# A change to a kernel

A Trainium2 kernel in raw Bass. Each change is traced through the code before it is run; then its result is given, and at the end why.

## The inputs

From the reference program:

~~~python
kernel_name = 'mk_perceiver_d1_seqx_r2_522e7c'
~~~

The reference program's inputs, by name, type and shape:

~~~text
x: float32 [1, 256, 512]
ctx_1024: float32 [1, 25088, 512]
L0_xattn_Wq: float32 [512, 512]
L0_xattn_Wk: float32 [512, 512]
L0_xattn_Wv: float32 [512, 512]
L0_xattn_gq: float32 [32]
L0_xattn_bq: float32 [32]
L0_xattn_gk: float32 [32]
L0_xattn_bk: float32 [32]
L0_xattn_Wp: float32 [512, 512]
L0_xattn_bp: float32 [512]
L0_attn_qkv_w: float32 [512, 1536]
L0_attn_qkv_b: float32 [1536]
L0_attn_out_w: float32 [512, 512]
L0_attn_out_b: float32 [512]
L0_ffn_ln_g: float32 [512]
L0_ffn_ln_b: float32 [512]
L0_ffn_router_w: float32 [512, 8]
L0_ffn_up_W: float32 [8, 512, 2048]
L0_ffn_up_b: float32 [8, 2048]
L0_ffn_down_W: float32 [8, 2048, 512]
L0_ffn_down_b: float32 [8, 512]
L0_ffn_spec0_W: float32 [2, 2048, 2048]
L0_ffn_spec0_b: float32 [2, 2048]
L0_ffn_ln0_g: float32 [2, 2048]
L0_ffn_ln0_b: float32 [2, 2048]
L0_ffn_spec1a_W: float32 [2, 2048, 1024]
L0_ffn_spec1a_b: float32 [2, 1024]
L0_ffn_spec1b_W: float32 [2, 1024, 2048]
L0_ffn_spec1b_b: float32 [2, 2048]
L0_ffn_ln1_g: float32 [2, 2048]
L0_ffn_ln1_b: float32 [2, 2048]
L0_ffn_spec2_W: float32 [2, 2048, 2048]
L0_ffn_spec2_b: float32 [2, 2048]
~~~

## The kernel

This version passes the check below. Parts that the changes do not touch are left out, as marked.

~~~python
from contextlib import ExitStack
import concourse.bass as bass
from concourse import mybir
TOK, C, H, D = 256, 512, 16, 32
NK = 25088
P = 128
TT, CT = TOK // P, C // P
KT = NK // P
HG = P // D
NG = H // HG
# ... lines 11 to 16 stand in the diff
LAYERS = [
    ("up0", "gelu", 4, "xn", "h1", 0),
    ("up1", "gelu", 4, "xn", "h2", 1),
    ("spec0", "norm", 16, "h1", "pre", 0),
    ("spec1a", "gelu", 16, "h2", "h1", 1),
    ("spec1b", "norm", 8, "h1", "pre", 1),
    ("down0", "down", 16, "h2", "y", 0),
    ("up2", "gelu", 4, "xn", "h1", 2),
    ("spec2", "gelu", 16, "h1", "h2", 2),
    ("down2", "down", 16, "h2", "y", 2),
    ("up3", "gelu", 4, "xn", "h2", 3),
# ... lines 28 to 36 left out
LAST_READER = {"up0": ("down1", 1), "up1": ("down3", 1), "spec1a": ("spec0", 0), "norm spec0": ("spec1a", 0),
               "up2": ("spec1b", 0), "spec2": ("down0", 0), "norm spec1b": ("spec2", 0), "up3": ("down2", 0)}
# ... lines 39 to 53 left out
CHUNK_BASE, FILL_BASE, EARLY_BASE, STAGE_BASE = {}, {}, {}, {}
# ... lines 55 to 62 left out
SOURCE = {"spec0": "up0", "spec1a": "up1", "spec1b": "spec1a", "spec2": "up2",
          "down0": "spec0", "down1": "spec1b", "down2": "spec2", "down3": "up3"}
COLS, BIAS_COLS = {}, 0
# ... lines 66 to 72 left out
def perceiver_block(nc, a, out, NKT=KT):
    f32, f32r = mybir.dt.float32, mybir.dt.float32r
    ALU, ACT, AX = mybir.AluOpType, mybir.ActivationFunctionType, mybir.AxisListType.X
    nq = (NKT - 4) // UNROLL
    life = ExitStack()
    with life:
        def sb(name, shape, dt=f32, scope=life):
            return scope.enter_context(nc.sbuf_tensor(name, shape, dt))
        def ps(name, shape, scope):
            return scope.enter_context(nc.psum_tensor(name, shape, f32))
# ... lines 83 to 85 left out
        def once(name):
            if name not in named:
                named[name] = sem(name)
            return named[name]
# ... lines 90 to 104 left out
        for i in range(WR):
            if i == WR // 2:
                late_slots = ExitStack()
                qkv_w = sb("qkv_w", [P, CT, 3 * C], f32, late_slots)
                wp = sb("wp", [P, CT, C], f32, late_slots)
# ... lines 110 to 114 left out
        xn = sb("x_norm", [P, TT, C])
        ident = sb("ident", [P, P])
        neg_half = sb("neg_half", [P, 1])
        stat = sb("stat", [P, 4, 32])
        row_stat = sb("row_stat", [P, TT, 6])
        row_mean = sb("row_mean", [P, TT, 2])
# ... lines 121 to 124 left out
        rows = sb("bias_rows", [P, 5, C], f32, early)
        out_w = sb("out_w", [P, CT, C], f32, early)
        lnv = sb("ln_rows", [P, 2, C], f32, early)
        attn = ExitStack()
        raw = [sb(f"ctx_raw{i}", [P, CT, P], f32, attn) for i in range(4)]
        ctx_hi = [sb(f"ctx_hi{i}", [P, CT, P], f32r, attn) for i in range(2)]
        ctx_lo = [sb(f"ctx_lo{i}", [P, CT, P], f32r, attn) for i in range(2)]
        wk_hi = sb("wk_hi", [P, CT, C], f32r, attn)
        wk_lo = sb("wk_lo", [P, CT, C], f32r, attn)
        wv_hi = sb("wv_hi", [P, CT, C], f32r, attn)
        wv_lo = sb("wv_lo", [P, CT, C], f32r, attn)
        q_hi = sb("q_hi", [P, NG, TOK], f32r, attn)
        q_lo = sb("q_lo", [P, NG, TOK], f32r, attn)
        k_c = sb("k_centred", [P, H, D], f32, attn)
        k_sq = sb("k_sq", [P, H, D], f32, attn)
        k_var = sb("k_var", [P, 3, H], f32, attn)
        k_eps = sb("k_eps", [P, 1], f32, attn)
        k_n = sb("k_n", [P, H, D], f32, attn)
        kt_hi = [sb(f"kt_hi{i}", [P, NG, P], f32r, attn) for i in range(2)]
        kt_lo = [sb(f"kt_lo{i}", [P, NG, P], f32r, attn) for i in range(2)]
        v_sb = [sb(f"v_sb{i}", [P, C], f32, attn) for i in range(4)]
        probs = [early_probs, [sb(f"odd_probs{i}", [P, HG, 2, TOK], f32, attn) for i in range(2)]]
        zeros = probs[1][1][:, 0].rearrange("p j t -> p (j t)")
        psum_a = ExitStack()
        o_ps = ps("o_ps", [P, NG, TOK], psum_a)
        kv_ps = ps("kv_ps", [P, 2, C], psum_a)
        s_ps = ps("s_ps", [P, HG, 2, TOK], psum_a)
# ... lines 152 to 173 stand in the diff
        pre = sb("pre", [P, FT, TOK], f32, ffn)
        stage = [sb(f"stage{i}", [P, TOK], f32, ffn) for i in range(4)]
        sq = [sb(f"sq{i}", [P, 4, TOK], f32, ffn) for i in range(2)]
        sq_total = sb("sq_total", [P, 4, TOK], f32, ffn)
        hid["xn"] = (sb("xn_hi", [P, CT, TOK], f32r, ffn), sb("xn_lo", [P, CT, TOK], f32r, ffn))
        gate_t = sb("gate_t", [E, TOK], f32, ffn)
        mean_w = sb("mean_w", [P, P], f32, ffn)
# ... lines 181 to 186 left out
        y_ps = ps("y_ps", [P, TT, C], psum_f)
        f_ps = ps("f_ps", [P, 4, 512], psum_f)
        m_ps = ps("m_ps", [P, 2, 512], psum_f)
# ... lines 190 to 193 left out
        nx_t, nx = pre[:, 0:CT], as_rows(pre[:, 8:12])
        q_turned_in = s_ps[:, 0:2].rearrange("p a b t -> p (a b) t")
        k_dram = [nc.dram_tensor(f"k_dram{i}", (P, HG, C // HG), f32).ap() for i in range(2)]
# ... lines 197 to 207 left out
        s_made, probs_made, av_made = sem("s_made"), sem("probs_made"), sem("av_made")
# ... lines 209 to 221 left out
        def wait(eng, s, v):
            if not isinstance(v, int) or v > 0:
                eng.wait_ge(s, v)
# ... lines 225 to 238 left out
        def per_row(ap2, n):
            return ap2.unsqueeze(2).to_broadcast([ap2.shape[0], ap2.shape[1], n])
        def repeat(ap2, n):
            return ap2.unsqueeze(1).to_broadcast([ap2.shape[0], n, ap2.shape[1]])
# ... lines 243 to 262 left out
        def _(sp):
            for name, dst in (("x", x), ("wq", wq), ("wk", wk), ("wv", wv), ("head_vecs", head_vecs)):
                sp.dma_start(dst[:], a[name]).then_inc(once(name + "_in"), 16)
            def load_ctx(it, r):
                wait(sp, ctx_lo_made, n_of(it, r, 1, -3))
# ... lines 268 to 275 left out
            for name, dst in (("bias_rows", rows), ("out_w", out_w), ("ln_rows", lnv),
                              ("router_w", router_w), ("down_b", down_b), ("bias_cols", vec)):
                sp.dma_start(dst[:], a[name]).then_inc(once(name + "_in"), 16)
            sp.wait_ge(once("q_parts_made"), 1)
            for name, dst in (("wp", wp), ("qkv_w", qkv_w)):
                sp.dma_start(dst[:], a[name]).then_inc(once(name + "_in"), 16)
            def put_keys(it, r):
                sp.wait_ge(k_blocked, n_of(it, r, 1, 1))
                for b in range(HG):
                    sp.dma_start(k_dram[r % 2][:, b].rearrange("(q d) n -> d q n", q=HG),
                                 k_blocks[r % 2][b * D:(b + 1) * D]).then_inc(k_put[r % 2], 16)
            def get_keys(it, r):
                sp.wait_ge(k_put[r % 2], moved(it, r, HG))
# ... lines 289 to 308 left out
        def _(pool):
            g = nc.gpsimd
            own, count = sem("pool_own"), [0]
            def link(ins):
                count[0] += 1
                ins.then_inc(own, 1)
                pool.wait_ge(own, count[0])
            def deviations(n, tag):
                pool.wait_ge(once(tag + "_var"), 1)
                g.tensor_tensor(stat[:, 2, 0:n], stat[:, 3, 0:n], neg_half[:].to_broadcast([P, n]),
                                ALU.pow).then_inc(once(tag + "_dev"), 1)
# ... lines 320 to 322 left out
            link(g.affine_select(out=ident[:], in_=ident[:], compare_op=ALU.not_equal, fill=1.0,
                                 base=0, pattern=[[-1, P]], channel_multiplier=1))
            c3 = centre[:].rearrange("p (b d) -> p b d", b=HG)
            link(g.memset(centre[:], -1.0 / D))
            link(g.affine_select(out=c3, in_=c3, compare_op=ALU.is_ge, fill=0.0, base=0,
                                 pattern=[[-D, HG], [0, D]], channel_multiplier=1))
            link(g.affine_select(out=c3, in_=c3, compare_op=ALU.is_ge, fill=0.0, base=D - 1,
                                 pattern=[[D, HG], [0, D]], channel_multiplier=-1))
            g.tensor_tensor(centre[:], centre[:], ident[:], ALU.add).then_inc(once("consts"), 1)
# ... lines 332 to 334 left out
            def low_part(it, r):
                pool.wait_ge(ctx_hi_made, n_of(it, r, 1, 1))
                wait(pool, v_made, n_of(it, r, 1, -1))
                g.tensor_tensor(ctx_lo[r % 2][:], raw[r % 4][:], ctx_hi[r % 2][:].bitcast(f32),
                                ALU.subtract).then_inc(ctx_lo_made, 1)
            def deviation(it, r):
                pool.wait_ge(k_sum_made, n_of(it, r, 1, 1))
                g.tensor_tensor(k_var[:, 1], k_var[:, 0], k_eps[:].to_broadcast([P, H]), ALU.add)\
                    .then_inc(k_var_made, 1)
                pool.wait_ge(k_var_made, n_of(it, r, 1, 1))
                wait(pool, k_normed, n_of(it, r))
                g.tensor_tensor(k_var[:, 2], k_var[:, 1], neg_half[:].to_broadcast([P, H]), ALU.pow)\
# ... lines 347 to 353 left out
            deviations(TT * H, "q")
            deviation(0, 0)
            step(0, 1)
            step(0, 2)
            step(0, 3)
            with pool.Fori(0, nq - 1) as it:
                for r in range(4, 8):
                    step(it, r)
            for r in range(4, 8):
                step(nq - 1, r, last=(r == 7))
# ... lines 364 to 386 stand in the diff
            def sigmoid(it, r, half):
                act.wait_ge(s_made, n_of(it, r, 2, half + 1))
                wait(act, av_made, n_of(it, r, 2, half - 1))
                s.activation(probs[r % 2][half][:], s_ps[:], ACT.Sigmoid).then_inc(probs_made, 1)
            def square(it, r):
                act.wait_ge(k_made, n_of(it, r, 1, 1))
                wait(act, k_sum_made, n_of(it, r))
                s.activation(k_sq[:].rearrange("p h d -> p (h d)"), kv_ps[:, 0], ACT.Square,
                             scale=float(D) ** -0.5).then_inc(k_sq_made, 1)
                wait(act, k_normed, n_of(it, r))
                s.activation(k_c[:].rearrange("p h d -> p (h d)"), kv_ps[:, 0], ACT.Copy)\
# ... lines 398 to 407 left out
            two_tiles(0, 2)
            with act.Fori(0, nq) as it:
                two_tiles(it, 4)
                two_tiles(it, 6)
            for half in range(2):
                sigmoid(nq, 2, half)
# ... lines 414 to 420 stand in the diff
                s.activation(w_hi[i][:], w_raw[i % RAW][:], ACT.Copy).then_inc(w_hi_made, 1)
# ... lines 422 to 430 stand in the diff
            def column(key, half, q, per_q, more):
                first, per = COLS[key]
                i = at(half, per, q, per_q, first + more)
                return vec[:, i:i + 1] if isinstance(i, int) else vec[:, bass.ds(i, 1)]
            def wait_free(half, writer):
                reader, back = LAST_READER[writer]
                if half >= back:
                    act.wait_ge(w_used, (half - back) * CHUNKS_HALF + CHUNK_BASE[reader] + CHUNKS[reader] + 4)
            def apply(half, norm, n):
                k0 = NORMS.index(norm)
                act.wait_ge(scaled, half * 8 + 4 * k0 + n // 4 + 1)
                act.wait_ge(h_made, half * TILES_HALF + STAGE_BASE[norm] + n + 1)
                if n == 0:
                    wait_free(half, "norm " + norm)
                targets = [stage[n % 4][:], hid[NORM_OUT[norm]][0][:, n]]
                for dst in targets[:1] if vector_high(norm, n) else targets:
                    ins = s.activation(dst, pre[:, n], ACT.Gelu if k0 == 0 else ACT.Identity,
# ... lines 448 to 450 left out
            def squares(half, norm):
                k0 = NORMS.index(norm)
# ... lines 453 to 457 left out
            for half in range(HALVES):
                for name, kind, kt, src, dst, e in LAYERS:
                    per = OUT_TILES[name] // CHUNKS[name]
                    if half == 0 and name == "spec0":
                        act.wait_ge(once("logits_less_max"), 1)
                        s.activation(rt[:, 1], rt[:, 0], ACT.Exp).then_inc(once("router_exp"), 1)
                    if kind == "gelu":
                        wait_free(half, name)
                    for q in quads(act, name, kt):
                        for i in range(4):
# ... lines 468 to 494 left out
                            step, norm = hook(name, q, i)
# ... lines 496 to 498 left out
        def _(dve):
            v = nc.vector
            own, count = sem("dve_own"), [0]
            def link(ins):
                count[0] += 1
                ins.then_inc(own, 1)
                dve.wait_ge(own, count[0])
                return ins
            def low(half, q, base, i):
                dve.wait_ge(w_hi_made, at(half, CHUNKS_HALF, q, 4, base + i + 1))
                v.tensor_tensor(w_lo[i][:], w_raw[i % RAW][:], w_hi[i][:].bitcast(f32), ALU.subtract)\
                    .then_inc(w_lo_made, 1)
            def row_stats(src, tag):
# ... lines 512 to 514 left out
                v.tensor_scalar(stat[:, 3, 0:TT], row_mean[:, :, 1], 1e-5, None, ALU.add)\
                    .then_inc(once(tag + "_var"), 1)
                dve.wait_ge(once(tag + "_dev"), 1)
            def layernorm_rows(dst, src, tag):
                row_stats(src, tag)
                for i in range(TT):
                    v.tensor_scalar(dst[:, i], src[:, i], row_mean[:, i, 0:1], stat[:, 2, i:i + 1],
                                    ALU.subtract, ALU.mult).then_inc(once(tag + "n_made"), 1)
            def layernorm(dst, src, cen, sqr, eps, tag, meanwhile):
# ... lines 524 to 527 left out
                dve.sem_inc(once(tag + "_read"), 1)
                link(v.tensor_tensor(sqr, cen, cen, ALU.mult))
                link(v.tensor_reduce(stat[:, 1, 0:n], sqr, AX, ALU.add))
                v.tensor_scalar(stat[:, 3, 0:n], stat[:, 1, 0:n], 1.0 / w, eps, ALU.mult, ALU.add)\
                    .then_inc(once(tag + "_var"), 1)
                meanwhile()
                dve.wait_ge(once(tag + "_dev"), 1)
                link(v.tensor_tensor(dst, cen, per_row(stat[:, 2, 0:n], w), ALU.mult))
            def high_part(it, r):
# ... lines 537 to 542 left out
                wait(dve, v_made, n_of(it, r, 1, -1))
                v.tensor_copy(ctx_hi[r % 2][:], raw[r % 4][:]).then_inc(ctx_hi_made, 1)
            def split_keys(it, r):
                dve.wait_ge(k_moved[r % 2], moved(it, r))
                wait(dve, s_made, n_of(it, r, 2, -2))
# ... lines 548 to 551 left out
                v.tensor_tensor(lo, rows_, hi.bitcast(f32), ALU.subtract).then_inc(kt_lo_made, 1)
            def copy_values(it, r):
                dve.wait_ge(v_made, n_of(it, r, 1, 1))
                wait(dve, av_made, n_of(it, r, 2, -4))
                v.tensor_copy(v_sb[r % 4][:], kv_ps[:, 1]).then_inc(v_copied, 1)
            def sum_squares(it, r):
                dve.wait_ge(k_sq_made, n_of(it, r, 1, 1))
                v.tensor_reduce(k_var[:, 0], k_sq[:], AX, ALU.add).then_inc(k_sum_made, 1)
            def normalise(it, r):
                dve.wait_ge(k_kept, n_of(it, r, 1, 1))
                dve.wait_ge(k_dev_made, n_of(it, r, 1, 1))
                wait(dve, k_blocked, n_of(it, r))
# ... lines 564 to 566 left out
                wait(dve, kt_lo_made, n_of(it, r, 1, -1))
                v.transpose(k_blocks[r % 2][:].rearrange("p q (g k) -> p q g k", g=NG),
                            k_n[:].rearrange("p (g q) d -> p q g d", g=NG)).then_inc(k_blocked, 1)
# ... lines 570 to 588 left out
            v.tensor_copy(x_t[:], o_ps[:]).then_inc(once("x_t_made"), 1)
# ... lines 590 to 594 left out
            dve.sem_inc(once("wk_split"), 1)
# ... lines 596 to 603 left out
            gq, bq, gk, bk = (repeat(head_vecs[:, i], TT * H) for i in range(4))
            link(v.tensor_tensor(qn, qn, gq, ALU.mult))
            link(v.tensor_tensor(qn, qn, bq, ALU.add))
            link(v.tensor_scalar(big[0][:], big[0][:], float(D) ** -0.5, None, ALU.mult))
            link(v.tensor_tensor(tmp, qn, bk, ALU.mult))
            link(v.tensor_reduce(stat[:, 0, 0:TT * H], tmp, AX, ALU.add))
            link(v.tensor_tensor(qn, qn, gk, ALU.mult))
            link(v.tensor_tensor(tmp[:, :, 0:D - 1], qn[:, :, 0:D - 1],
                                 qn[:, :, D - 1:D].to_broadcast([P, TT * H, D - 1]), ALU.subtract))
            v.tensor_copy(tmp[:, :, D - 1], stat[:, 0, 0:TT * H]).then_inc(once("q_rows_made"), 1)
            dve.wait_ge(once("q_turned"), 1)
            link(v.tensor_copy(q_hi[:], q_turned_in))
            v.tensor_tensor(q_lo[:], q_turned_in, q_hi[:].bitcast(f32), ALU.subtract)\
# ... lines 617 to 621 left out
            split_keys(0, 0)
            normalise(0, 1)
            copy_values(0, 1)
            two_tiles(0, 2)
            with dve.Fori(0, nq - 1) as it:
                two_tiles(it, 4)
                two_tiles(it, 6)
# ... lines 629 to 698 stand in the diff
                rows_ = slice(i * P, (i + 1) * P)
                dve.wait_ge(once("nx_turned"), i + 1)
                link(v.tensor_copy(xn_hi[:, :, rows_], turned[i]))
                v.tensor_tensor(xn_lo[:, :, rows_], turned[i], xn_hi[:, :, rows_].bitcast(f32),
                                ALU.subtract).then_inc(once("xn_split"), 1)
# ... lines 704 to 713 stand in the diff
                lg = m_ps[:, 0, 0:TT * E].rearrange("p (t e) -> p t e", t=TT)
                link(v.tensor_reduce(rt[:, 2, :, 0], lg, AX, ALU.max))
                v.tensor_tensor(rt[:, 0], lg, per_row(rt[:, 2, :, 0], E), ALU.subtract)\
                    .then_inc(once("logits_less_max"), 1)
            def router_gates():
                dve.wait_ge(once("router_exp"), 1)
                link(v.tensor_reduce(rt[:, 2, :, 0], rt[:, 1], AX, ALU.add))
                link(v.reciprocal(rt[:, 2, :, 1], rt[:, 2, :, 0]))
                link(v.tensor_tensor(rt[:, 3], rt[:, 1], per_row(rt[:, 2, :, 1], E), ALU.mult))
                dve.wait_ge(once("router_consts"), 1)
                shape = [P, TT, E, E]
                mine = rt[:, 3].unsqueeze(3).to_broadcast(shape)
                others = rt[:, 3].unsqueeze(2).to_broadcast(shape)
                link(v.tensor_tensor(cmp[0][:], others, mine, ALU.is_gt))
                link(v.tensor_tensor(cmp[1][:], others, mine, ALU.is_equal))
                link(v.tensor_tensor(cmp[1][:], cmp[1][:], lower[:].unsqueeze(1).to_broadcast(shape), ALU.mult))
                link(v.tensor_tensor(cmp[0][:], cmp[0][:], cmp[1][:], ALU.add))
                link(v.tensor_reduce(rt[:, 4], cmp[0][:], AX, ALU.add))
                link(v.tensor_scalar(rt[:, 4], rt[:, 4], 2.0, None, ALU.is_lt))
                link(v.tensor_tensor(rt[:, 5], rt[:, 4], rt[:, 3], ALU.mult))
                link(v.tensor_reduce(rt[:, 2, :, 0], rt[:, 5], AX, ALU.add))
                link(v.reciprocal(rt[:, 2, :, 1], rt[:, 2, :, 0]))
                v.tensor_tensor(rt[:, 5], rt[:, 5], per_row(rt[:, 2, :, 1], E), ALU.mult)\
                    .then_inc(once("gates"), 1)
            def low_tile(half, q, per_q, name, dst, n):
# ... lines 739 to 742 left out
                v.tensor_tensor(lo, stage[n % 4][:], hi.bitcast(f32), ALU.subtract).then_inc(h_made, 1)
            def low_applied(half, norm, n):
                dve.wait_ge(applied, half * (2 * FT) + FT * NORMS.index(norm) + n + 1)
# ... lines 746 to 748 left out
                v.tensor_tensor(lo, stage[n % 4][:], hi.bitcast(f32), ALU.subtract).then_inc(h_made, 1)
            def normalisation(half, step, norm):
                k0 = NORMS.index(norm) if norm else 0
                var, root, scratch = moment[:, 1], moment[:, 2], moment[:, 3]
                if step == "mean":
# ... lines 754 to 756 left out
                    for k in range(4):
                        part = pre[:, 4 * k:4 * k + 4]
# ... lines 759 to 786 left out
                if step == "scale":
                    for k in range(4):
                        part = pre[:, 4 * k:4 * k + 4]
                        v.tensor_tensor(part, part, repeat(root, 4), ALU.mult).then_inc(scaled, 1)
# ... lines 791 to 797 left out
            def add_expert(half, name, e, i):
# ... lines 799 to 804 left out
                v.scalar_tensor_tensor(x[:, i], y_ps[:, i], rt[:, 5, i, (E // 2) * half + e:(E // 2) * half + e + 1],
                                       x[:, i], ALU.mult, ALU.add).then_inc(y_read, 1)
            def router_step(name, q, i):
# ... lines 808 to 810 left out
                if (name, q, i) == ("spec1b", 1, 0):
                    dve.wait_ge(once("x_with_rows"), 1)
                    for t in range(TT):
                        dve.wait_ge(y_made, t + 1)
                        v.tensor_tensor(x[:, t], x[:, t], y_ps[:, t], ALU.add).then_inc(y_read, 1)
# ... lines 816 to 843 left out
        def _(pe):
            t = nc.tensor
            def turn_rows(dst, src_rows, made, turned):
                for i in range(TT):
                    pe.wait_ge(once(made), i + 1)
                    for c in range(CT):
                        ins = t.transpose(dst(c, i), src_rows[:, i, c * P:(c + 1) * P], ident[:])
                    ins.then_inc(once(turned), 1)
            pe.wait_ge(once("consts"), 1)
            pe.wait_ge(once("wk_in"), 16)
            for c in range(CT):
                for b in range(CT):
                    dst = s_ps[:, c, b // 2, (b % 2) * P:(b % 2 + 1) * P]
# ... lines 857 to 866 left out
            def project(it, r, which, c, n):
                hi, lo = ((wk_hi, wk_lo), (wv_hi, wv_lo))[which]
                left, right = ((ctx_hi, hi), (ctx_lo, hi), (ctx_hi, lo))[n]
                ins = t.matmul(kv_ps[:, which], left[r % 2][:, c], right[:, c],
                               start=(c == 0 and n == 0), stop=(c == CT - 1 and n == 2))
                if c == CT - 1 and n == 2:
                    ins.then_inc((k_made, v_made)[which], 1)
            def projection(it, r, first, last):
                for m in range(first, last):
                    if m == 0:
                        pe.wait_ge(ctx_lo_made, n_of(it, r, 1, 1))
                        wait(pe, k_kept, n_of(it, r))
                    if m == 12:
                        wait(pe, v_copied, n_of(it, r))
                    project(it, r, m // 12, m % 12 // 3, m % 3)
            def scores(it, r, half):
                pe.wait_ge(kt_lo_made, n_of(it, r, 1, 1))
                wait(pe, probs_made, n_of(it, r, 2, half))
                hi, lo = kt_hi[r % 2], kt_lo[r % 2]
                for j in range(2):
                    grp = 2 * half + j
                    for n, (k, q) in enumerate(((hi, q_hi), (hi, q_lo), (lo, q_hi))):
                        for h in range(HG):
                            own = slice(D * h, D * h + D)
# ... lines 891 to 893 left out
            def attend(it, r, half):
                pe.wait_ge(probs_made, n_of(it, r, 2, half + 1))
                pe.wait_ge(v_copied, n_of(it, r, 1, 1))
                for j in range(2):
                    grp = 2 * half + j
                    for h in range(HG):
                        first = P * grp + D * h
                        ins = t.matmul(o_ps[D * h:D * h + D, grp], v_sb[r % 4][:, first:first + D],
                                       probs[r % 2][half][:, h, j], start=False, stop=False, skip_group_check=True)
                ins.then_inc(av_made, 1)
# ... lines 904 to 919 left out
            ins.then_inc(av_made, 2)
# ... lines 921 to 924 left out
            for grp in range(NG):
                for i in range(TT):
                    ins = t.transpose(q_turned_in[:, grp, i * P:(i + 1) * P],
                                      big[1][:, i, grp * P:(grp + 1) * P], ident[:])
            ins.then_inc(once("q_turned"), 1)
            pe.wait_ge(once("q_parts_made"), 1)
            pe.sem_inc(w_used, 2)
# ... lines 932 to 936 left out
            scores(nq, 2, 0)
            for tile in (0, 1):
                for half in range(2):
                    attend(nq, tile, half)
            scores(nq, 2, 1)
            scores(nq, 3, 0)
            for half in range(2):
                attend(nq, 2, half)
# ... lines 945 to 1009 stand in the diff
                    pe.wait_ge(once("nx_t_made"), TT)
                    pe.wait_ge(once("router_w_in"), 16)
                    for t_ in range(TT):
                        for c in range(CT):
                            ins = t.matmul(m_ps[:, 0, t_ * E:(t_ + 1) * E], nx_t[:, c, t_ * P:(t_ + 1) * P],
                                           router_w[:, c], start=(c == 0), stop=(c == CT - 1))
                    ins.then_inc(once("logits"), 1)
                if (name, q, i) == ("spec1a", 1, 3):
                    pe.wait_ge(once("gates"), 1)
                    pe.wait_ge(mean_copied, 1)
                    for t_ in range(TT):
                        ins = t.transpose(m_ps[0:E, 0, TOK + t_ * P:TOK + (t_ + 1) * P], rt[:, 5, t_], ident[:])
# ... lines 1022 to 1028 left out
            def moments(half, step, norm):
                k0 = NORMS.index(norm) if norm else 0
# ... lines 1031 to 1040 left out
            for half in range(HALVES):
                for name, kind, kt, src, dst, e in LAYERS:
# ... lines 1043 to 1046 left out
                    def source(k):
                        if src != "xn":
                            made = STAGE_BASE[SOURCE[name]] + k + 1 + 4
                            pe.wait_ge(h_made, half * TILES_HALF + made)
                    for q in quads(pe, name, kt):
                        for i in range(4):
# ... lines 1053 to 1068 left out
                            for j in range(per):
# ... lines 1070 to 1073 left out
                                cols = slice(j * P, (j + 1) * P)
# ... lines 1075 to 1107 left out
        for name, kind, kt, src, dst, e in LAYERS:
# ... lines 1109 to 1143 left out
~~~

## The check

Each version is built for the chip and then run in the instruction-level simulator with its race detector on. The run must end, and the outputs must be finite and agree with the reference within bounds. A version can fail by a data race, a semaphore race, a deadlock, NaN or inf, wrong values, a read of memory that it has not written, or a refusal by the build. The simulator fills memory that was never written with NaN and refuses most reads of bytes that still belong to an earlier tile. The race detector takes semaphore waits and drains, with what follows from them, as order. Queue order serves between TensorE's matmuls and transposes, except in the row-tile case below; on another engine it does not order a compute instruction's write after an earlier compute instruction's read, whatever the distance. It also counts as data races, when nothing orders them, two engines on one PSUM bank and 32-partition quadrant, reads included; two matmuls from different row tiles of one tiling mode into one bank and quadrant; and two Pool instructions in which different Q7 cores both read or both write the same 16 partitions, the cores being counted from each operand's start partition. A wait on an engine's compute instruction covers its earlier compute instructions. Most reads of SBUF or PSUM bytes last written under another tensor's name are refused, padding included.

## Change 1, to the kernel above

~~~diff
--- before.py
+++ after.py
@@ -11,6 +11,7 @@
 F, E, HALVES = 2048, 8, 2
 FT = F // P
 UNROLL = 4
+Q, K, V = 0, 1, 2
 CHUNK = 2048
 WR = 4
 RAW = 2
@@ -152,22 +153,27 @@
         psum_a.close()
         attn.close()
         mid = ExitStack()
+        qkv = sb("qkv", [P, TT, 3 * C], f32, mid)
+        qk_t = sb("qk_t", [P, 2, NG, TOK], f32, mid)
+        first_scores = sb("first_scores", [P, HG, NG, P], f32, mid)
+        later_scores = sb("later_scores", [P, HG, NG, P], f32, mid)
+        mid_t = sb("mid_t", [P, CT, TOK], f32, mid)
+        causal = sb("causal", [P, P], f32, mid)
+        ones = sb("ones", [P, P], f32, mid)
+        norm = sb("norm", [P, TT, H], f32, mid)
         o_t = sb("o_t", [P, NG, TOK], f32, mid)
-        qkv = sb("qkv", [P, TT, 3 * C], f32, mid)
         qk_min = sb("qk_min", [P, TT, 2 * C], f32, mid)
-        qk_max = sb("qk_max", [P, TT, 2 * C], f32, mid)
-        ones = sb("ones", [P, D], f32, mid)
-        qk_t = sb("qk_t", [P, 2, NG, TOK], f32, mid)
-        mid_t = sb("mid_t", [P, CT, TOK], f32, mid)
-        causal = sb("causal", [P, TOK + P], f32, mid)
-        masked = [sb(f"masked{i}", [P, TOK + P], f32, mid) for i in range(8)]
-        lin_norm = sb("lin_norm", [P, CT, TOK], f32, mid)
+        qk_new = sb("qk_new", [P, TT, 2 * C], f32, mid)
         mid.close()
         early.close()
         psum_m = ExitStack()
-        pm = ps("pm", [P, 4, 512], psum_m)
-        po = ps("po", [P, 4, 512], psum_m)
+        mid_ps = ps("mid_ps", [P, 8, 512], psum_m)
         psum_m.close()
+        cross_bank, x1_bank, key_sum_bank = (2, 3), (4, 5), (4, 5)
+        piece_bank = {(0, K): 0, (0, Q): 1, (0, V): 6, (1, K): 7, (1, Q): 2, (1, V): 3}
+        turned_bank = {(0, K): 0, (0, Q): 1, (1, K): 7, (1, Q): 2}
+        old_bank, new_bank = (0, 1, 4, 6), (2, 3, 5, 7)
+        first_values_bank, later_values_bank, self_bank = 5, (4, 0), (6, 7)
         ffn = ExitStack()
         hid = {n: (sb(f"{n}_hi", [P, FT, TOK], f32r, ffn), sb(f"{n}_lo", [P, FT, TOK], f32r, ffn))
                for n in ("h1", "h2")}
@@ -364,23 +370,28 @@
             pool.wait_ge(once("xn_made"), TT)
             pool.wait_ge(once("bias_rows_in"), 16)
             g.tensor_tensor(x[:], x[:], repeat(rows[:, 0], TT), ALU.add).then_inc(once("x_offset"), 1)
-            pool.wait_ge(once("attention_done"), 2)
+            pool.wait_ge(once("o_low"), 1)
+            pool.wait_ge(once("o_high"), 1)
             link(g.memset(causal[:], 1.0))
-            for first, n in ((0, TOK), (TOK, P)):
-                link(g.affine_select(out=causal[:, first:first + n], in_=causal[:, first:first + n],
-                                     compare_op=ALU.is_ge, fill=0.0, base=0, pattern=[[1, n]],
-                                     channel_multiplier=-1))
+            link(g.affine_select(out=causal[:], in_=causal[:], compare_op=ALU.is_ge, fill=0.0, base=0,
+                                 pattern=[[1, P]], channel_multiplier=-1))
             g.memset(ones[:], 1.0).then_inc(once("mid_consts"), 1)
-            deviations(TT, "x1")
+            def half_deviations(tag, first, n):
+                for i in range(TT):
+                    pool.wait_ge(once(tag + "_var"), i + 1)
+                    cols = slice(first + n * i, first + n * (i + 1))
+                    g.tensor_tensor(stat[:, 2, cols], stat[:, 3, cols], neg_half[:].to_broadcast([P, n]),
+                                    ALU.pow).then_inc(once(tag + "_dev"), 1)
+            half_deviations("x1", 0, 1)
             pool.wait_ge(once("x1n_made"), TT)
             g.tensor_tensor(x[:], x[:], repeat(rows[:, 1], TT), ALU.add).then_inc(once("x1_offset"), 1)
-            pool.wait_ge(once("x2_made"), TT)
+            pool.wait_ge(once("x2_made"), 1)
             link(g.memset(mean_w[:], 1.0 / F))
             link(g.memset(lower[:], 1.0))
             g.affine_select(out=lower[:], in_=lower[:], compare_op=ALU.is_ge, fill=0.0, base=-1,
                             pattern=[[1, E], [-1, E]], channel_multiplier=0)\
                 .then_inc(once("router_consts"), 1)
-            deviations(2 * TT, "x2")
+            half_deviations("x2", 4, 2)
         @block.scalar
         def _(act):
             s = nc.scalar
@@ -414,7 +425,7 @@
             for half in range(2):
                 sigmoid(nq, 3, half)
             act.wait_ge(av_made, 2 * (NKT + 1))
-            s.activation(o_t[:, 2:4], o_ps[:, 2:4], ACT.Copy).then_inc(once("attention_done"), 1)
+            s.activation(o_t[:, 2:4], o_ps[:, 2:4], ACT.Copy).then_inc(once("o_high"), 1)
             def high(half, q, base, i):
                 act.wait_ge(w_in[i % RAW], at(half, 8 * CHUNKS_HALF, q, 32, 8 * base + 16 * (i // 2 + 1)))
                 act.wait_ge(w_used, at(half, CHUNKS_HALF, q, 4, base + i + 1))
@@ -422,9 +433,39 @@
             high(0, 0, 0, 0)
             high(0, 0, 0, 1)
             for i in range(TT):
-                act.wait_ge(once("qk_min_made"), i + 1)
-                s.activation(qk_min[:, i], qk_min[:, i], ACT.Exp).then_inc(once("qk_exp"), 1)
+                act.wait_ge(once("x1n_turned"), i + 1)
+                s.activation(mid_t[:, 2:4, i * P:(i + 1) * P],
+                             mid_ps[:, x1_bank[i], 2 * P:4 * P].rearrange("p (c t) -> p c t", c=2),
+                             ACT.Copy).then_inc(once("x1_t_high"), 1)
+            def exponential(i, which):
+                act.wait_ge(once("qk_min_made"), 2 * i + (1 if which == K else 2))
+                part = qk_min[:, i, which * C:(which + 1) * C]
+                s.activation(part, part, ACT.Exp).then_inc(once("qk_exp"), 1)
+            def copy_turned(i, which):
+                act.wait_ge(once("qk_turned"), 2 * i + (1 if which == K else 2))
+                s.activation(qk_t[:, which, :, i * P:(i + 1) * P],
+                             mid_ps[:, turned_bank[i, which]].rearrange("p (g t) -> p g t", g=NG),
+                             ACT.Copy).then_inc(once("qk_t_made"), 1)
+            for i in range(TT):
+                exponential(i, K)
+                exponential(i, Q)
+            copy_turned(0, K)
+            copy_turned(0, Q)
             high(0, 0, 0, 2)
+            copy_turned(1, K)
+            copy_turned(1, Q)
+            act.wait_ge(once("first_values"), 1)
+            s.activation(mid_t[:, :, 0:P], mid_ps[:, first_values_bank].rearrange("p (c t) -> p c t", c=CT),
+                         ACT.Copy).then_inc(once("first_values_t"), 1)
+            act.wait_ge(once("old_scores"), 1)
+            for h in (3, 2, 0, 1):
+                s.activation(first_scores[:, h], mid_ps[:, old_bank[h]].rearrange("p (g t) -> p g t", g=NG),
+                             ACT.Copy).then_inc(once("old_copied"), 1)
+            for j in range(2):
+                act.wait_ge(once("later_values"), j + 1)
+                s.activation(mid_t[:, 2 * j:2 * j + 2, P:TOK],
+                             mid_ps[:, later_values_bank[j], 0:TOK].rearrange("p (c t) -> p c t", c=2),
+                             ACT.Copy).then_inc(once("later_values_t"), 1)
             high(0, 0, 0, 3)
             act.sem_inc(f_read, 4)
             act.wait_ge(once("bias_cols_in"), 16)
@@ -629,70 +670,85 @@
             two_tiles(nq - 1, 4)
             two_tiles(nq - 1, 6)
             split_keys(nq, 3)
-            dve.wait_ge(av_made, 2 * (NKT + 1))
-            v.tensor_copy(o_t[:, 0:2], o_ps[:, 0:2]).then_inc(once("attention_done"), 1)
+            dve.wait_ge(av_made, 2 * (NKT + 1) - 1)
+            v.tensor_copy(o_t[:, 0:2], o_ps[:, 0:2]).then_inc(once("o_low"), 1)
             dve.wait_ge(once("x_offset"), 1)
             for i in range(TT):
                 dve.wait_ge(once("cross_made"), i + 1)
-                link(v.tensor_tensor(x[:, i], x[:, i], pm[:, i], ALU.add))
-            layernorm_rows(xn, x, "x1")
+                link(v.tensor_tensor(x[:, i], x[:, i], mid_ps[:, cross_bank[i]], ALU.add))
+                link(v.bn_stats(row_stat[:, i], x[:, i]))
+                link(v.bn_aggr(row_mean[:, i], row_stat[:, i]))
+                v.tensor_scalar(stat[:, 3, i:i + 1], row_mean[:, i, 1:2], 1e-5, None, ALU.add)\
+                    .then_inc(once("x1_var"), 1)
+            for i in range(TT):
+                dve.wait_ge(once("x1_dev"), i + 1)
+                v.tensor_scalar(xn[:, i], x[:, i], row_mean[:, i, 0:1], stat[:, 2, i:i + 1],
+                                ALU.subtract, ALU.mult).then_inc(once("x1n_made"), 1)
             for i in range(TT):
                 dve.wait_ge(once("x1n_turned"), i + 1)
-                v.tensor_copy(mid_t[:, :, i * P:(i + 1) * P],
-                              po[:, i].rearrange("p (c t) -> p c t", c=CT)).then_inc(once("x1_t_made"), 1)
+                v.tensor_copy(mid_t[:, 0:2, i * P:(i + 1) * P],
+                              mid_ps[:, x1_bank[i], 0:2 * P].rearrange("p (c t) -> p c t", c=2))\
+                    .then_inc(once("x1_t_low"), 1)
+            def with_bias(i, which, n):
+                dve.wait_ge(once("piece_made"), n)
+                return v.tensor_tensor(qkv[:, i, which * C:(which + 1) * C], mid_ps[:, piece_bank[i, which]],
+                                       rows[:, 2 + which], ALU.add)
+            def feature(i, which):
+                n = 3 * i + (1 if which == K else 2)
+                part = slice(which * C, (which + 1) * C)
+                link(with_bias(i, which, n))
+                v.tensor_scalar(qk_min[:, i, part], qkv[:, i, part], 0.0, None, ALU.min)\
+                    .then_inc(once("qk_min_made"), 1)
+                dve.wait_ge(once("qk_exp"), 2 * i + (1 if which == K else 2))
+                return v.scalar_tensor_tensor(qk_new[:, i, part], qkv[:, i, part], 0.0, qk_min[:, i, part],
+                                              ALU.max, ALU.add)
+            def normalise_queries(i):
+                by_head = [t[:, i, 0:C].rearrange("p (h d) -> p h d", h=H) for t in (qk_min, qk_new)]
+                dve.wait_ge(once("key_sums"), i + 1)
+                link(v.tensor_tensor(qk_min[:, i, 0:C], mid_ps[:, key_sum_bank[i]], qk_new[:, i, 0:C], ALU.mult))
+                link(v.tensor_reduce(norm[:, i], by_head[0], AX, ALU.add))
+                link(v.tensor_scalar(norm[:, i], norm[:, i], 1e-6, None, ALU.add))
+                link(v.reciprocal(norm[:, i], norm[:, i]))
+                v.tensor_tensor(by_head[1], by_head[1], per_row(norm[:, i], D), ALU.mult)\
+                    .then_inc(once("queries_made"), 1)
             low(0, 0, 0, 0)
-            low(0, 0, 0, 1)
             for i in range(TT):
-                dve.wait_ge(once("qkv_made"), i + 1)
-                link(v.tensor_tensor(qkv[:, i], pm[:, 0:3].rearrange("p a b -> p (a b)"),
-                                     rows[:, 2:5].rearrange("p a b -> p (a b)"), ALU.add))
-                dve.sem_inc(once("qkv_copied"), 1)
-                v.tensor_scalar(qk_min[:, i], qkv[:, i, 0:2 * C], 0.0, None, ALU.min)\
-                    .then_inc(once("qk_min_made"), 1)
-                link(v.tensor_scalar(qk_max[:, i], qkv[:, i, 0:2 * C], 0.0, None, ALU.max))
-                dve.wait_ge(once("qk_exp"), i + 1)
-                v.tensor_tensor(qk_max[:, i], qk_max[:, i], qk_min[:, i], ALU.add)\
-                    .then_inc(once("qk_made"), 1)
-            for i in range(TT):
-                dve.wait_ge(once("qk_turned"), i + 1)
-                for k in range(2):
-                    v.tensor_copy(qk_t[:, k, :, i * P:(i + 1) * P],
-                                  po[:, 2 * i + k].rearrange("p (g t) -> p g t", g=NG))\
-                        .then_inc(once("qk_t_made"), 1)
+                feature(i, K).then_inc(once("keys_made"), 1)
+                link(feature(i, Q))
+                if i == 0:
+                    with_bias(i, V, 3).then_inc(once("values_made"), 1)
+                normalise_queries(i)
+                if i == 0:
+                    low(0, 0, 0, 1)
+            with_bias(1, V, 6).then_inc(once("values_made"), 1)
             dve.wait_ge(once("mid_consts"), 1)
-            for h in range(H):
-                dve.wait_ge(once("lin_scores"), h + 1)
-                wait(dve, once("lin_used"), h // HG - 1)
-                v.tensor_tensor(masked[h % 8][:], pm[:, h % 4, 0:TOK + P], causal[:], ALU.mult)\
-                    .then_inc(once("lin_masked"), 1)
-            for grp in range(NG):
-                dve.wait_ge(once("lin_used"), grp + 1)
-                values, weights = po[:, grp, 0:TOK], po[:, grp, TOK:2 * TOK]
-                link(v.tensor_scalar(lin_norm[:, grp], weights, 1e-6, None, ALU.add))
-                link(v.reciprocal(lin_norm[:, grp], lin_norm[:, grp]))
-                v.tensor_tensor(mid_t[:, grp], values, lin_norm[:, grp], ALU.mult)\
-                    .then_inc(once("lin_t_made"), 1)
-            low(0, 0, 0, 2)
-            low(0, 0, 0, 3)
+            dve.wait_ge(once("first_scores"), 1)
+            for h in range(HG):
+                v.tensor_tensor(first_scores[:, h], mid_ps[:, old_bank[h]].rearrange("p (g t) -> p g t", g=NG),
+                                repeat(causal[:], NG), ALU.mult).then_inc(once("first_masked"), 1)
+            dve.wait_ge(once("new_scores"), 1)
+            for h in range(HG):
+                v.tensor_tensor(later_scores[:, h], mid_ps[:, new_bank[h]].rearrange("p (g t) -> p g t", g=NG),
+                                repeat(causal[:], NG), ALU.mult).then_inc(once("later_masked"), 1)
             dve.wait_ge(once("x1_offset"), 1)
+            dve.wait_ge(once("ln_rows_in"), 16)
             for i in range(TT):
                 dve.wait_ge(once("self_made"), i + 1)
-                v.tensor_tensor(x[:, i], x[:, i], pm[:, 2 + i], ALU.add).then_inc(once("x2_made"), 1)
-            dve.wait_ge(once("x2_made"), TT)
-            for i in range(TT):
+                link(v.tensor_tensor(x[:, i], x[:, i], mid_ps[:, self_bank[i]], ALU.add))
+                dve.sem_inc(once("x2_made"), 1)
                 link(v.bn_stats(row_stat[:, i], x[:, i]))
                 link(v.bn_aggr(row_mean[:, i], row_stat[:, i]))
-            v.tensor_scalar(stat[:, 3, 0:TT], row_mean[:, :, 1], 1.0 + 1e-5, 1e-10, ALU.mult, ALU.add)
-            v.tensor_scalar(stat[:, 3, TT:2 * TT], row_mean[:, :, 1], 1e-5, None, ALU.add)\
-                .then_inc(once("x2_var"), 1)
-            dve.wait_ge(once("ln_rows_in"), 16)
-            for i in range(TT):
+                v.tensor_scalar(stat[:, 3, 4 + 2 * i:5 + 2 * i], row_mean[:, i, 1:2], 1.0 + 1e-5, 1e-10,
+                                ALU.mult, ALU.add)
+                v.tensor_scalar(stat[:, 3, 5 + 2 * i:6 + 2 * i], row_mean[:, i, 1:2], 1e-5, None, ALU.add)\
+                    .then_inc(once("x2_var"), 1)
                 link(v.scalar_tensor_tensor(nx[:, i], x[:, i], row_mean[:, i, 0:1], lnv[:, 0],
                                             ALU.subtract, ALU.mult))
-            dve.wait_ge(once("x2_dev"), 1)
-            for i in range(TT):
-                v.scalar_tensor_tensor(nx[:, i], nx[:, i], stat[:, 2, i:i + 1], lnv[:, 1],
+                dve.wait_ge(once("x2_dev"), i + 1)
+                v.scalar_tensor_tensor(nx[:, i], nx[:, i], stat[:, 2, 4 + 2 * i:5 + 2 * i], lnv[:, 1],
                                        ALU.mult, ALU.add).then_inc(once("nx_made"), 1)
+                if i == 0:
+                    low(0, 0, 0, 2)
             turned = [y_ps[:, i].rearrange("p (c t) -> p c t", c=CT) for i in range(TT)]
             xn_hi, xn_lo = hid["xn"]
             for i in range(TT):
@@ -704,10 +760,11 @@
             for i in range(TT):
                 v.tensor_copy(nx_t[:, :, i * P:(i + 1) * P], turned[i]).then_inc(once("nx_t_made"), 1)
             for i in range(TT):
-                v.tensor_scalar(xn[:, i], x[:, i], row_mean[:, i, 0:1], stat[:, 2, TT + i:TT + i + 1],
+                v.tensor_scalar(xn[:, i], x[:, i], row_mean[:, i, 0:1], stat[:, 2, 5 + 2 * i:6 + 2 * i],
                                 ALU.subtract, ALU.mult).then_inc(once("xn_rows_made"), 1)
             dve.wait_ge(once("xn_rows_made"), TT)
             v.tensor_tensor(x[:], x[:], xn[:], ALU.add).then_inc(once("x_with_rows"), 1)
+            low(0, 0, 0, 3)
             dve.sem_inc(h_made, 4)
             def router_logits():
                 dve.wait_ge(once("logits"), 1)
@@ -945,65 +1002,98 @@
             scores(nq, 3, 1)
             for half in range(2):
                 attend(nq, 3, half)
-            pe.wait_ge(once("attention_done"), 2)
+            def cross(c, i):
+                return t.matmul(mid_ps[:, cross_bank[i]], o_t[:, c, i * P:(i + 1) * P], wp[:, c],
+                                start=(c == 0), stop=(c == CT - 1))
             pe.wait_ge(once("wp_in"), 16)
+            pe.wait_ge(once("o_low"), 1)
+            for c in range(2):
+                for i in range(TT):
+                    cross(c, i)
+            pe.wait_ge(once("o_high"), 1)
             for i in range(TT):
+                cross(2, i)
+                cross(3, i).then_inc(once("cross_made"), 1)
+            turn_rows(lambda c, i: mid_ps[:, x1_bank[i], c * P:(c + 1) * P], xn, "x1n_made", "x1n_turned")
+            def piece(i, which):
+                pe.wait_ge(once("x1_t_low"), i + 1)
+                pe.wait_ge(once("x1_t_high"), i + 1)
                 for c in range(CT):
-                    ins = t.matmul(pm[:, i], o_t[:, c, i * P:(i + 1) * P], wp[:, c],
-                                   start=(c == 0), stop=(c == CT - 1))
-                ins.then_inc(once("cross_made"), 1)
-            turn_rows(lambda c, i: po[:, i, c * P:(c + 1) * P], xn, "x1n_made", "x1n_turned")
+                    ins = t.matmul(mid_ps[:, piece_bank[i, which]], mid_t[:, c, i * P:(i + 1) * P],
+                                   qkv_w[:, c, which * C:(which + 1) * C], start=(c == 0), stop=(c == CT - 1))
+                ins.then_inc(once("piece_made"), 1)
+            def key_sums(i):
+                pe.wait_ge(once("mid_consts"), 1)
+                for j in range(i + 1):
+                    pe.wait_ge(once("keys_made"), j + 1)
+                    ins = t.matmul(mid_ps[:, key_sum_bank[i]], (causal if j == i else ones)[:],
+                                   qk_new[:, j, C:2 * C], start=(j == 0), stop=(j == i))
+                ins.then_inc(once("key_sums"), 1)
+            def turn(i, which):
+                pe.wait_ge(once("keys_made" if which == K else "queries_made"), i + 1)
+                for grp in range(NG):
+                    ins = t.transpose(mid_ps[:, turned_bank[i, which], grp * P:(grp + 1) * P],
+                                      qk_new[:, i, which * C + grp * P:which * C + (grp + 1) * P], ident[:])
+                ins.then_inc(once("qk_turned"), 1)
+            def lin_scores(banks, keys, queries, made):
+                for grp in range(NG):
+                    for h in range(HG):
+                        own = slice(D * h, D * h + D)
+                        ins = t.matmul(mid_ps[:, banks[h], grp * P:(grp + 1) * P],
+                                       qk_t[own, K, grp, keys * P:(keys + 1) * P],
+                                       qk_t[own, Q, grp, queries * P:(queries + 1) * P], start=True, stop=True)
+                ins.then_inc(once(made), 1)
+            def lin_values(dst, grp, keys, scores, start, stop):
+                for h in range(HG):
+                    first = 2 * C + P * grp + D * h
+                    ins = t.matmul(dst[D * h:D * h + D], qkv[:, keys, first:first + D], scores[:, h, grp],
+                                   start=start, stop=stop, skip_group_check=True)
+                return ins
             pe.wait_ge(once("qkv_w_in"), 16)
-            for i in range(TT):
-                pe.wait_ge(once("x1_t_made"), i + 1)
-                wait(pe, once("qkv_copied"), i)
-                for k in range(3):
-                    for c in range(CT):
-                        ins = t.matmul(pm[:, k], mid_t[:, c, i * P:(i + 1) * P],
-                                       qkv_w[:, c, k * C:(k + 1) * C], start=(c == 0), stop=(c == CT - 1))
-                ins.then_inc(once("qkv_made"), 1)
+            for which in (K, Q, V):
+                piece(0, which)
+            key_sums(0)
+            piece(1, K)
+            piece(1, Q)
             pe.sem_inc(w_used, 2)
-            for i in range(TT):
-                pe.wait_ge(once("qk_made"), i + 1)
-                for k in range(2):
-                    for grp in range(NG):
-                        ins = t.transpose(po[:, 2 * i + k, grp * P:(grp + 1) * P],
-                                          qk_max[:, i, k * C + grp * P:k * C + (grp + 1) * P], ident[:])
-                ins.then_inc(once("qk_turned"), 1)
-            def lin_scores(h):
-                grp, first = h // HG, D * (h % HG)
-                q, k = (qk_t[first:first + D, i, grp] for i in range(2))
-                pe.wait_ge(once("qk_t_made"), 2 * TT)
-                wait(pe, once("lin_masked"), h - 3)
-                t.matmul(pm[:, h % 4, 0:TOK], k[:, 0:P], q, start=True, stop=True)
-                t.matmul(pm[:, h % 4, TOK:TOK + P], k[:, P:TOK], q[:, P:TOK], start=True, stop=True)\
-                    .then_inc(once("lin_scores"), 1)
-            def lin_values(grp):
-                pe.wait_ge(once("lin_masked"), HG * (grp + 1))
-                for j in range(2):
-                    for i in range(TT):
-                        for h in range(HG):
-                            head = HG * grp + h
-                            left = ones[:] if j else qkv[:, i, 2 * C + D * head:2 * C + D * (head + 1)]
-                            ins = t.matmul(po[D * h:D * h + D, grp, j * TOK + i * P:(j + 1) * TOK],
-                                           left, masked[head % 8][:, i * TOK:TOK + i * P],
-                                           start=(i == 0), stop=(i == TT - 1), skip_group_check=True)
-                ins.then_inc(once("lin_used"), 1)
-            pe.wait_ge(once("mid_consts"), 1)
-            for h in range(HG):
-                lin_scores(h)
+            turn(0, K)
+            turn(0, Q)
+            key_sums(1)
+            piece(1, V)
+            pe.wait_ge(once("qk_t_made"), 2)
+            pe.wait_ge(once("values_made"), 1)
+            lin_scores(old_bank, 0, 0, "first_scores")
+            turn(1, K)
+            turn(1, Q)
+            pe.wait_ge(once("first_masked"), HG)
             for grp in range(NG):
-                if grp + 1 < NG:
-                    for h in range(HG):
-                        lin_scores(HG * (grp + 1) + h)
-                lin_values(grp)
-            pe.wait_ge(once("lin_t_made"), NG)
+                ins = lin_values(mid_ps[:, first_values_bank, grp * P:(grp + 1) * P], grp, 0, first_scores,
+                                 True, True)
+            ins.then_inc(once("first_values"), 1)
+            pe.wait_ge(once("qk_t_made"), 4)
+            lin_scores(old_bank, 0, 1, "old_scores")
+            pe.wait_ge(once("first_values_t"), 1)
+            pe.wait_ge(once("values_made"), 2)
+            lin_scores(new_bank, 1, 1, "new_scores")
             pe.wait_ge(once("out_w_in"), 16)
-            for i in range(TT):
-                for c in range(CT):
-                    ins = t.matmul(pm[:, 2 + i], mid_t[:, c, i * P:(i + 1) * P], out_w[:, c],
-                                   start=(c == 0), stop=(c == CT - 1))
-                ins.then_inc(once("self_made"), 1)
+            pe.wait_ge(once("old_copied"), 1)
+            for c in range(CT):
+                ins = t.matmul(mid_ps[:, self_bank[0]], mid_t[:, c, 0:P], out_w[:, c],
+                               start=(c == 0), stop=(c == CT - 1))
+            ins.then_inc(once("self_made"), 1)
+            pe.wait_ge(once("old_copied"), HG)
+            pe.wait_ge(once("later_masked"), HG)
+            for j in range(2):
+                for grp in (2 * j, 2 * j + 1):
+                    dst = mid_ps[:, later_values_bank[j], (grp - 2 * j) * P:(grp - 2 * j + 1) * P]
+                    lin_values(dst, grp, 0, first_scores, True, False)
+                    ins = lin_values(dst, grp, 1, later_scores, False, True)
+                ins.then_inc(once("later_values"), 1)
+            for c in range(CT):
+                pe.wait_ge(once("later_values_t"), c // 2 + 1)
+                ins = t.matmul(mid_ps[:, self_bank[1]], mid_t[:, c, P:TOK], out_w[:, c],
+                               start=(c == 0), stop=(c == CT - 1))
+            ins.then_inc(once("self_made"), 1)
             turn_rows(lambda c, i: y_ps[:, i, c * P:(c + 1) * P], nx, "nx_made", "nx_turned")
             def router(name, q, i):
                 if (name, q, i) == ("up1", 0, 0):
~~~

### Trace

1. Hunks in order.
 - Constants Q, K, V = 0, 1, 2 are added.
 - The `mid` buffers are reordered: `qkv`, `qk_t`, `first_scores`, `later_scores`, `mid_t`, `causal`, `ones`, `norm`, `o_t`, `qk_min`, `qk_new`. `pm` and `po` become `mid_ps` [P, 8, 512], with bank tables.
 - Pool: waits on `o_low`/`o_high`, a smaller `causal`, `half_deviations`, and `x2_made` lowered to 1.
 - ACT: `o_high`, copies of `x1_bank` upper halves, exponentials, copies of turned keys and queries, old scores, values, and moved `high(0, 0, 0, 2)`.
 - DVE: `o_low` one `av_made` earlier, per-row statistics, lower halves of `x1_bank`, features, masks, self sums, moved `low`.
 - PE: split cross matmuls, `piece`, `key_sums`, `turn`, scores, values, self output, with `pe.sem_inc(w_used, 2)` after `piece(1, Q)`.

2. PSUM size. 8 × 512 × 4 = 16384 bytes per partition, which is exactly eight 2 KiB banks. `psum_a` was closed first, and it held `o_ps` (4·256·4 = 4096, banks 0-1), `kv_ps` (banks 2-3) and `s_ps` (8192, banks 4-7). So each `mid_ps[:, b]` is one bank, if the allocation starts at bank 0, as a full-size tensor must.

3. Is `o_low` early enough? DVE waits `av_made >= 2 * (NKT + 1) - 1`. The startup gives 2 and each half-tile gives 1, so the last value, 2·NKT + 2, belongs to `attend(nq, 3, 1)`, which writes groups 2 and 3. DVE reads groups 0 and 1, bank 0. PE is then in bank 1, so there is no bank conflict. On the SBUF side, the destination `o_t` must miss what that last `attend` still reads: `v_sb[3]` and `probs[1][1]`. In `mid`, `o_t` starts at 12288 + 8192 + 8192 + 8192 + 4096 + 512 + 512 + 128 = 42112 and ends at 46208. In `attn`, the same bytes lie in `wv_lo` (40960 to 49152), while `v_sb` begins beyond 71000. `wv_lo` was last read by the value projection of the last tile, earlier on PE. The wait on `av_made` covers it, so this closes.

4. Cross matmuls. Banks 2 and 3 are accumulated interleaved, but the two groups are in different banks, so each `start` clears only its own. `o_high` is written by ACT and waited on before `cross(2, i)`. DVE reads bank `cross_bank[i]` after `cross_made >= i + 1`. With i = 0 it reads bank 2 while PE may write bank 3, which is allowed.

5. Row statistics. DVE increments `x1_var` per row, Pool answers with `x1_dev` per row, and columns `0 + 1·i` match on both sides. `xn` rows then feed `turn_rows`, which writes row i into `x1_bank[i]`: bank 4, then bank 5, with one `x1n_turned` per row.

6. Who evacuates bank 4? ACT runs `act.wait_ge(once("x1n_turned"), i + 1)` and then reads `mid_ps[:, x1_bank[i], 2 * P:4 * P]`. DVE runs `dve.wait_ge(once("x1n_turned"), i + 1)` and then reads `mid_ps[:, x1_bank[i], 0:2 * P]`. For i = 0 both need only the value 1, and both access bank 4: DVE bytes 0 to 1023, ACT bytes 1024 to 2047, on all 128 partitions. Disjoint columns do not separate them, because the bank is 2 KiB. The Trainium skill's PSUM page states that a ScalarE read together with a VectorE read on one bank and quadrant raises the collision error, disjoint columns included, and the check counts reads.

7. Could something else order that pair? ACT increments `x1_t_high` and DVE increments `x1_t_low`; only PE's `piece` waits on them. Before this read, ACT has `o_high` and `high(0, 0, 0, 0)`, `high(0, 0, 0, 1)`, whose waits are `w_in` and `w_used`. DVE's last waits are `x1_dev` and `x1n_turned`. Neither engine waits on the other's read. For i = 1 the pair repeats on bank 5 with value 2. ACT's read of row 0 against DVE's of row 1 uses different banks, but the same-row pairs stay unordered. This is a data race independent of timing.

8. Next, the `w_used` release. `high(0, 0, 0, 2)` needs `w_used >= 3`, and the second `pe.sem_inc(w_used, 2)` gives 4. That increment is now issued after `piece(1, Q)`, while `piece(1, V)` comes later and reads `qkv_w[:, c, 2C:3C]`. ACT reaches the `high` after `copy_turned(0, Q)`, which needs `qk_turned` 2, produced by `turn(0, Q)`, still ahead of `piece(1, V)`. No ACT wait up to there covers `piece_made` 6 or `values_made` 2.
 `qkv_w` and `wp` (24576 + 8192 = 32768 bytes) are opened in `late_slots` at `i == WR // 2`, which suggests that the last two weight slots reuse those bytes. The lines that close the scope and allocate `w_hi` are left out, so this second suspicion is probable rather than proven.

9. Other banks, briefly. `turned_bank` reuses 0, 1, 7, 2 after the DVE bias reads, which the feature chain orders. `first_scores` go to `old_bank` (0, 1, 4, 6). Bank 6 held the value piece, guarded by `values_made` 1, and bank 4 the key sums, read before `queries_made` 1. `turn(1, *)` uses 7 and 2, away from the masks. `old_scores` overwrite those banks after `first_masked` 4. Scores from different row tiles h go to different banks, as the rule on row tiles asks. `lin_values` takes a full 128-row contraction and separate column quadrants.

10. Self output. `self_bank[0]` is 6, copied first by ACT (order 3, 2, 0, 1), so `old_copied` 1 frees bank 6. `later_values` use 4 and 0 after `old_copied` 4. `self_bank[1]` is 7 and is masked before `later_masked` 4. These close. Nothing in them touches the finding in step 7.

11. Early `nx` write. DVE writes `nx[:, 0]` after `self_made` 1 while PE still reads the scores and `mid_t`. `nx` sits 73728 bytes above the `early` base. The live `mid` buffers end at about 86000 minus the dead tail, that is 63488. That is below `nx`, so no fault is claimed.

12. Weighing. The pair in steps 6 and 7 is printed in full, is unordered on every schedule, and comes before the weight-slot hazard of step 8, which is also a race if the slots alias. No deadlock or build refusal appears ahead of it. The forecast is a data race reported on PSUM bank 4 between the ACT and DVE copies of the turned rows.

Verdict before the run: it fails with a data race (chance of passing: 4 in 100).

### Result

The version failed with a data race.

~~~text
PsumBankConflict: PSUM bank conflict (core 0): Activation READ(mid_ps) and the earlier DVE READ(mid_ps) both use PSUM bank 4, partitions 0-31, and nothing orders them: the earlier instruction is DVE instruction #1419 and engine Activation is only synchronized with DVE instructions through #1417.
Prior Instruction I-2538 : DVE TensorCopy wait:S[x1n_turned]>=1 out=[dt.float32@mid_t_set:[[1024, 128], [256, 2], [1, 128]]] in=[dt.float32@mid_ps_set+2048:[[4096, 128], [1, 256]]]  update:S[x1_t_low]++1
Current Instruction I-509 : ACT Activation wait:S[x1n_turned]>=1 out=[dt.float32@mid_t_set+512:[[1024, 128], [256, 2], [1, 128]]] in=[dt.float32@mid_ps_set+2304:[[4096, 128], [1, 256]], 0, 1, 0] func=ActivationFunctionType.Copy  update:S[x1_t_high]++1
~~~

## Trying a fix

Steps 6 and 7 found it: DVE #1419 and ACT I-509 both wait `x1n_turned` 1 and read bank 4, while ACT knows DVE only through #1417. ACT must wait for `x1_t_low`. Step 8's likely slot overlap also needs `piece_made` 6 before `high(0, 0, 0, 2)`.

~~~diff
--- before.py
+++ after.py
@@ -434,5 +434,5 @@
             high(0, 0, 0, 1)
             for i in range(TT):
-                act.wait_ge(once("x1n_turned"), i + 1)
+                act.wait_ge(once("x1_t_low"), i + 1)
                 s.activation(mid_t[:, 2:4, i * P:(i + 1) * P],
                              mid_ps[:, x1_bank[i], 2 * P:4 * P].rearrange("p (c t) -> p c t", c=2),
@@ -452,4 +452,5 @@
             copy_turned(0, K)
             copy_turned(0, Q)
+            act.wait_ge(once("piece_made"), 3 * TT)
             high(0, 0, 0, 2)
             copy_turned(1, K)
~~~

`x1_t_low` i + 1 follows both the turn and DVE's read of the same bank, for banks 4 and 5. `piece_made` reaches 6 without needing ACT beyond the exponentials, so neither wait closes a cycle. The other bank handovers close. What remains is the early write of `nx`, and unseen lines. Chance of passing: 76 in 100.

The patched version passed the check.

The run confirms that the `x1_t_low` wait closes the reported bank conflict in the simulator; the patched version was not run on a chip. It is a cure that gives up the overlap of the two copies of one row. Separate banks for the halves would be another place to mend. The `piece_made` wait rests on left-out lines about the weight slots, and no run tested it alone.

## Why change 1 failed

The deciding rule is in the check, and the Trainium skill's PSUM page states it too: two engines may not be on one bank and quadrant at once, reads and disjoint columns included. Before the change there was one reader of a turned row's bank, a DVE copy of all of `po[:, i]`.

A chip would be harmed if the reads overlap: that page reports ScalarE and VectorE reads colliding, with an error status and wrong data.

The trace in hindsight. The cause was reached rightly. Step 6 decided it, and step 7 closed the other possible orderings.

Step 11's "about 86000" does not follow from the printed code: the printed sizes give 62592 + 22528 = 85120. Its 63488 recounts correctly, as 22528 + 40960.

Step 8 rested on left-out lines for the aliasing of the weight slots. The patched version leaves `pe.sem_inc(w_used, 2)` before `piece(1, V)` but makes `high(0, 0, 0, 2)` wait for `piece_made` 6, which the last matmul of that piece gives. Whether the old order would have failed alone was not run.

The early write of `nx` of step 11, which the forecast named again, did no harm in the simulator: the patched version keeps that layout and the early write of `nx`, and it passed.

To carry over. When the evacuation of one PSUM tile is split between ScalarE and VectorE, check that the halves lie in different banks or quadrants, or that one engine waits for the other's read; disjoint columns and a shared producer semaphore do not separate two reads.
